# A change to a kernel

A Trainium2 kernel in raw Bass. Each change is traced through the code before it is run; then its result is given, and at the end why.

## The inputs

The reference program's inputs, by name, type and shape:

~~~text
L0_attn_hidden_states: float32 [4, 512, 256]
L0_attn_in_proj_w: float32 [1344, 256]
L0_attn_conv_w: float32 [768, 4]
L0_attn_conv_b: float32 [768]
L0_attn_dt_bias: float32 [64]
L0_attn_A_log: float32 [64]
L0_attn_D: float32 [64]
L0_attn_norm_w: float32 [512]
L0_attn_out_proj_w: float32 [256, 512]
L0_ffn_w_gate_up: float32 [2048, 256]
L0_ffn_w_proj: float32 [256, 1024]
~~~

## The kernel

This version passes the check below. Parts that the changes do not touch are left out, as marked.

~~~python
from contextlib import ExitStack
import numpy as np
import concourse.bass as bass
from concourse import mybir
F32 = mybir.dt.float32
F16 = mybir.dt.float16
BF16 = mybir.dt.bfloat16
ALU = mybir.AluOpType
ACT = mybir.ActivationFunctionType
P = 128
BATCH, SEQ, DM = 4, 512, 256
TPB = SEQ // P
TILES = BATCH * TPB
DIN, HEADS, STATE, TAPS = 512, 64, 128, 4
HD = DIN // HEADS
CONV = DIN + 2 * STATE
NCH = CONV // P
CB, CC = NCH - 2, NCH - 1
PROJ = DIN + CONV + HEADS
KT = DM // P
HID = 4 * DM
HALVES = HID // 512
HT = HID // P
GROUP = 64
EPS = 1e-5
EPS32 = float(np.finfo(np.float32).eps)
SIZES = [64, 32, 16, 8, 4, 2, 1]
LV = len(SIZES)
NSEG = LV + 1
SEG_END, SEG_START = LV - 1, LV
E_ALL, E_ONE = NSEG, NSEG + 1
ROUNDS = (NSEG + 2) // 2
XS2 = 2.0 ** 11
HS2 = 2.0 ** 10
_e = np.linspace(0.0, 1.0, 20001)[1:]
_z = _e / (2.0 + _e)
LOG1P = [float(c) for c in np.polynomial.polynomial.Polynomial.fit(_z * _z, np.log1p(_e) / _z, 5).convert().coef]
NQ = KT * 2 * HALVES + HT // 2
QR = 4
ITEMS = [[("level", l) for l in range(LV)] + [("off", 0)] * (i > 0) + [("state", 0)] * (i < TPB - 1)
         for i in range(TPB)]
FLAT = [(i, kind, l) for i in range(TPB) for kind, l in ITEMS[i]]
POOL_PRE = {1, 4}
N_ITEMS = len(FLAT)
def is_pre(kind, l):
    return kind == "state" or (kind == "level" and l < LV - 1)
def on_pool(kind, l):
    return kind == "level" and l in POOL_PRE
FIRST_OF = [sum(len(x) for x in ITEMS[:i]) for i in range(TPB + 1)]
PRE_AT = [sum(is_pre(k, l) for _, k, l in FLAT[:n]) for n in range(N_ITEMS + 1)]
PREP_AT = [sum(is_pre(k, l) and on_pool(k, l) for _, k, l in FLAT[:n]) for n in range(N_ITEMS + 1)]
PREV_AT = [PRE_AT[n] - PREP_AT[n] for n in range(N_ITEMS + 1)]
POST_AT = [sum(k != "state" for _, k, _ in FLAT[:n]) for n in range(N_ITEMS + 1)]
ST_AT = [sum(k == "state" for _, k, _ in FLAT[:n]) for n in range(N_ITEMS + 1)]
ITEM_OF_PRE = [n for n in range(N_ITEMS) if is_pre(FLAT[n][1], FLAT[n][2])]
N_PREP, N_PREV, N_POST, N_ST = PREP_AT[-1], PREV_AT[-1], POST_AT[-1], ST_AT[-1]
XR, TR = 4, 5
TURN_H, DOWN = 1, 2
GATE_UP = 3
GATE_Y, TURN_Y, MAMBA = 0, 4, 5
SIDE = 5
CB_NEXT = 6
DT_STEPS = 12
def user_before(n, ring, uses):
    if n >= ring:
        return 0, n - ring
    return 1, max(m for m in range(uses) if m % ring == n % ring)
def constants():
    k = np.arange(P)[:, None]
    r = np.arange(P)[None, :]
    seg, blk = [], []
# ... lines 72 to 79 left out
N_CONST = P * (1 + NSEG + 1 + LV)
def build(nc, x_in, wi_in, wo_in, wf_in, cw_in, cb_in, dtb_in, alog_in, d_in, nw_in, const_in, out):
    with ExitStack() as ctx:
        def sb(name, shape, dt=F32):
            return ctx.enter_context(nc.sbuf_tensor(name, shape, dt))
        def sem(name):
            return ctx.enter_context(nc.semaphore(name))
        bank = [ctx.enter_context(nc.psum_tensor(f"bank{i}", [P, 512], F32)) for i in range(8)]
        GB, UB = bank[0], bank[1]
        SCAN = [bank[2], bank[3]]
        TB = [bank[4], bank[5]]
        MB, OB = bank[6], bank[7]
# ... lines 92 to 104 left out
        def segm(k):
            return cst[:, P * (1 + k):P * (2 + k)]
# ... lines 107 to 176 left out
        def heads(ap):
            return ap.rearrange("p (h q) -> p h q", q=HD)
        def decay(t4, k):
            e = expo[:, t4, k, :] if isinstance(t4, int) else \
                expo[:, bass.ds(t4, 1), k, :].rearrange("p o h -> p (o h)")
            return spread(e)
        def at_expo(bb, k, n):
            e = expo[:, 0:TPB] if isinstance(bb, int) and bb % 2 == 0 else \
                expo[:, TPB:2 * TPB] if isinstance(bb, int) else expo[:, bass.ds((bb % 2) * TPB, TPB)]
            return e[:, :, k:k + n, :].rearrange("p i k h -> p k i h")
        def spread(ap):
            return ap.unsqueeze(2).to_broadcast([P, HEADS, HD])
        def at_tile(buf, t):
            return buf[:, t, :] if isinstance(t, int) else buf[:, bass.ds(t, 1), :].rearrange("p o n -> p (o n)")
        def at_tiles(buf, t, n):
            return buf[:, t:t + n, :] if isinstance(t, int) else buf[:, bass.ds(t, n), :]
        def tokens(buf, k, t, n):
            return buf[:, k, t:t + n] if isinstance(t, int) else buf[:, k, bass.ds(t, n)]
# ... lines 195 to 197 left out
            def bcast(v):
                return v.rearrange("(o n) -> o n", o=1).to_broadcast([P, HEADS])
# ... lines 200 to 220 left out
        def _(pe):
            mm = nc.tensor.matmul
            def front_a(bb):
                pe.wait_ge(s["ln_xn"], bb * TPB + TPB)
                for k in range(KT):
                    for i in range(TPB):
                        last = nc.tensor.transpose(TB[k][:, P * i:P * (i + 1)], xn[:, i, P * k:P * (k + 1)], ident)
                    last.then_inc(s["xnT_ps"], 1)
            def front_dt(bb):
                pe.wait_ge(s["xnT_sb"], bb * KT + KT)
                for i in range(TPB):
                    for k in range(KT):
                        last = mm(MB[:, HEADS * i:HEADS * (i + 1)], xnT[:, k, P * i:P * (i + 1)],
                                  wi[:, k, DIN + CONV:PROJ], start=k == 0, stop=k == KT - 1)
                last.then_inc(s["dt_ps"], 1)
            def front_gate(bb, i):
                if i >= 2:
                    pe.wait_ge(s["gate_silu"], bb * TPB + i - 1)
                for k in range(KT):
                    last = mm(bank[i % 2][:], xnT[:, k, P * i:P * (i + 1)], wi[:, k, 0:DIN],
                              start=k == 0, stop=k == KT - 1)
                last.then_inc(s["gate_ps"], 1)
            def channels(bb, c):
                if 2 <= c < CB:
                    pe.wait_ge(s["conv_d"], bb * NCH + c - 1)
                for k in range(KT):
                    last = mm(bank[c % 2][:], wi[:, k, DIN + P * c:DIN + P * (c + 1)], xnT[:, k, :],
                              start=k == 0, stop=k == KT - 1)
                last.then_inc(s["conv_ps"], 1)
            def back_x(bb, i):
                if i >= 2:
                    pe.wait_ge(s["xnat_sb"], bb * TPB + i - 1)
                for c in range(NCH - 2):
                    last = nc.tensor.transpose(TB[i % 2][:, P * c:P * (c + 1)], xcT[:, c, P * i:P * (i + 1)], ident)
                last.then_inc(s["xnat_ps"], 1)
            def back_b(bb):
                pe.wait_ge(s["xnat_sb"], bb * TPB + TPB - 1)
                for i in range(TPB):
                    last = nc.tensor.transpose(TB[0][:, P * i:P * (i + 1)], xcT[:, CB, P * i:P * (i + 1)], ident)
                last.then_inc(s["bnat_ps"], 1)
            def exponents(bb, rounds):
                da = da_all[:].rearrange("p i h -> p (i h)")
                for r in rounds:
                    if r >= 2:
                        pe.wait_ge(s["seg_exp"], bb * ROUNDS + r - 1)
                    for k in range(2 * r, min(2 * r + 2, NSEG + 1)):
                        n = TPB * HEADS * (k - 2 * r)
                        last = mm(TB[r % 2][:, n:n + TPB * HEADS], segm(k) if k < NSEG else ones, da,
                                  start=True, stop=True)
                    last.then_inc(s["seg_ps"], 1)
            def prepare(b, i):
                mm(OB[:, 0:P], xcT[:, CB, P * i:P * (i + 1)], xcT[:, CC, P * i:P * (i + 1)], start=True, stop=True)\
                    .then_inc(s["g_ps"], 1)
            def gate_up(b, i, q):
                if q == 1:
                    pe.wait_ge(s["ffn_h"], b * 2 * TPB + 2 * i + 1)
                for part, (dst, c0) in enumerate(((GB, 0), (UB, HALVES))):
                    n = 0
                    for half in (xhi, xlo):
                        for k in range(KT):
                            last = mm(dst[:], tokens(half, k, (b % 2) * SEQ + P * i, P), wq[:, 2 * HALVES * k + c0 + q, :],
                                      start=n == 0, stop=n == 2 * KT - 1)
                            n += 1
                last.then_inc(s["gu_ps"], 1)
            def scan_item(b, n, first):
                i, kind, l = FLAT[n]
                back, m = user_before(n, 2, N_ITEMS)
# ... lines 288 to 309 left out
                else:
                    lhs = bnat[:, i, :]
                mm(SCAN[n % 2][:], lhs, rhs, start=True, stop=True).then_inc(s["item_ps"], 1)
            def turn_h(t):
                pe.wait_ge(s["h_norm"], t + 1)
                for g in range(2):
                    for j in range(4):
                        c = 4 * g + j
                        last = nc.tensor.transpose(TB[g][:, P * j:P * (j + 1)], hn[:, P * c:P * (c + 1)], ident)
                    last.then_inc(s["hT_ps"], 1)
            def ffn_down(t):
                n = 0
                for g in range(2):
                    pe.wait_ge(s["hlo_sb"], 2 * t + g + 1)
                    for c in range(4 * g, 4 * g + 4):
                        for half in (hhiT, hloT):
                            last = mm(OB[:, 0:DM], half[:, P * c:P * (c + 1)],
                                      wq[:, KT * 2 * HALVES + c // 2, DM * (c % 2):DM * (c % 2 + 1)],
                                      start=n == 0, stop=n == 2 * HT - 1)
                            n += 1
                last.then_inc(s["ffn_ps"], 1)
            def turn_y(t):
                pe.wait_ge(s["hg_sb"], t + 1)
                for c in range(DIN // P):
                    last = nc.tensor.transpose(TB[0][:, P * c:P * (c + 1)], hg[:, P * c:P * (c + 1)], ident)
                last.then_inc(s["hgT_ps"], 1)
            def mamba_down(t):
                pe.wait_ge(s["hgT_sb"], t + 1)
                for c in range(DIN // P):
                    last = mm(MB[:, 0:DM], hgT[:, P * c:P * (c + 1)], wo[:, c, :], start=c == 0, stop=c == DIN // P - 1)
                last.then_inc(s["mamba_ps"], 1)
            def side(bb, i, j, first):
                if i == 0 and j == 0:
                    front_a(bb)
                if i == 0 and j == 1:
                    if not first:
                        pe.wait_ge(s["mamba_out"], (bb - 1) * TPB)
                    front_dt(bb)
                if i > 0 and j == 0:
                    pe.wait_ge(s["ffn_h"], ((bb - 1) * TPB + i) * 2 + 2)
                if i == 1 and j < 2:
                    front_gate(bb, 2 * j)
                    front_gate(bb, 2 * j + 1)
                if i == 1 and j == 2:
                    pe.wait_ge(s["dt_step"], (bb + 1) * DT_STEPS)
                    exponents(bb, range(2))
                if i == 1 and j == 3:
                    exponents(bb, range(2, ROUNDS))
                if i == 2:
                    channels(bb, j)
                if i == 3 and j < 2:
                    channels(bb, CB + j)
                if i == 3 and j == 2:
                    back_x(bb, 0)
                    back_x(bb, 1)
                if i == 3 and j == 3:
                    back_x(bb, 2)
                    back_x(bb, 3)
                    back_b(bb)
            def sequence(b, first, more):
                for i in range(TPB):
                    t = b * TPB + i
                    lo, hi = FIRST_OF[i], FIRST_OF[i + 1]
                    tail = i > 0 or not first
                    if i == 0:
                        pe.wait_ge(s["conv_d"], b * NCH + NCH)
                    elif i == 2 and more:
                        pe.wait_ge(s["gate_silu"], (b + 1) * TPB + TPB)
                    elif i == 3 and more:
                        pe.wait_ge(s["conv_d"], (b + 1) * NCH + NCH - 2)
                    else:
                        pe.wait_ge(s["ffn_h"], t * 2)
                    gate_up(b, i, 0)
                    for n in range(lo, hi):
                        scan_item(b, n, first)
                        if n == lo + TURN_H and tail:
                            if i == 0:
                                pe.wait_ge(s["bnat_sb"], b + 1)
                            elif i == 1 and more:
                                pe.wait_ge(s["xlo_sb"], (b + 2) * KT)
                            elif i == 2 and more:
                                pe.wait_ge(s["seg_exp"], (b + 2) * ROUNDS)
                            turn_h(t - 1)
                        if n == lo + DOWN and tail:
                            pe.wait_ge(s["g_masked"], t + 1)
                            ffn_down(t - 1)
                        if n == lo + GATE_UP:
                            gate_up(b, i, 1)
                        if n == lo + TURN_Y and tail:
                            turn_y(t - 1)
                        if n == lo + MAMBA and tail:
                            if i == 1 and more:
                                pe.wait_ge(s["dt_raw"], b + 2)
                            elif i > 1 or not first:
                                pe.wait_ge(s["mamba_out"], t - 1)
                            mamba_down(t - 1)
                        if more and n >= lo + SIDE and n - lo - SIDE < 3:
                            side(b + 1, i, n - lo - SIDE, first)
                        if n == lo + CB_NEXT and i < TPB - 1:
                            if tail:
                                pe.wait_ge(s["ffn_out"], t)
                            else:
                                pe.wait_ge(s["g_masked"], 1)
                            prepare(b, i + 1)
                    if more:
                        side(b + 1, i, 3, first)
                if more:
                    pe.wait_ge(s["ffn_out"], (b + 1) * TPB - 1)
                    pe.wait_ge(s["conv_out"], (b + 2) * NCH)
                    prepare(b + 1, 0)
            pe.wait_ge(s["const_in"], 16)
            pe.wait_ge(s["wi_in"], 16)
            front_a(0)
            front_dt(0)
            for i in range(TPB):
                front_gate(0, i)
            pe.wait_ge(s["gate_silu"], TPB)
            for c in range(NCH):
                if c == CB:
                    pe.wait_ge(s["conv_d"], NCH - 2)
                channels(0, c)
            pe.wait_ge(s["xlo_sb"], KT)
            pe.wait_ge(s["conv_out"], NCH - 2)
            for i in range(TPB):
                back_x(0, i)
            pe.wait_ge(s["conv_out"], NCH - 1)
            back_b(0)
            pe.wait_ge(s["groups_set"], 3)
# ... lines 438 to 445 left out
            pe.wait_ge(s["bnat_sb"], 1)
            pe.wait_ge(s["dt_step"], DT_STEPS)
            exponents(0, range(ROUNDS))
            pe.wait_ge(s["seg_exp"], ROUNDS)
            pe.wait_ge(s["conv_out"], NCH)
            prepare(0, 0)
            pe.wait_ge(s["q_done"], NQ)
# ... lines 453 to 460 left out
            turn_y(TILES - 1)
            pe.wait_ge(s["mamba_out"], TILES - 1)
            mamba_down(TILES - 1)
        @block.scalar
        def _(act):
            def run(out_ap, in_ap, func, name, **kw):
                nc.scalar.activation(out_ap, in_ap, func, **kw).then_inc(s[name], 1)
            def front_a(bb):
                for k in range(KT):
                    act.wait_ge(s["xnT_ps"], bb * KT + k + 1)
                    run(xnT[:, k, :], TB[k][:], ACT.Copy, "xnT_sb")
                    run(tokens(xhi, k, (bb % 2) * SEQ, SEQ), TB[k][:], ACT.Copy, "xhi_sb", scale=XS2)
            def front_dt(bb):
                act.wait_ge(s["dt_neg"], bb + 1)
                run(dexp[:], dneg[:], ACT.Exp, "dt_exp")
            def front_gate(bb, i):
                act.wait_ge(s["gate_ps"], bb * TPB + i + 1)
                run(at_tile(sgate, (bb % 2) * TPB + i), bank[i % 2][:], ACT.Silu, "gate_silu")
            def taps(bb, c):
                act.wait_ge(s["conv_ps"], bb * NCH + c + 1)
                if c >= 2:
                    act.wait_ge(s["conv_out"], bb * NCH + c - 1)
                run(ca[:, c % 2, :], bank[c % 2][:], ACT.Identity, "conv_a",
                    scale=convw[:, c, 3:4], bias=convb[:, c:c + 1])
                run(cb[:, c % 2, 1:SEQ], bank[c % 2][:, 0:SEQ - 1], ACT.Copy, "conv_b", scale=convw[:, c, 2:3])
            def conv_silu(bb, c):
                act.wait_ge(s["conv_e"], bb * NCH + c + 1)
                run(xcT[:, c, :], ca[:, c % 2, :], ACT.Silu, "conv_out")
            def back_x(bb, i):
                act.wait_ge(s["xnat_ps"], bb * TPB + i + 1)
                run(xnat[:, i, :], TB[i % 2][:], ACT.Copy, "xnat_sb")
            def back_b(bb):
                act.wait_ge(s["bnat_ps"], bb + 1)
                run(bnat[:].rearrange("p i n -> p (i n)"), TB[0][:], ACT.Copy, "bnat_sb")
            def exponents(bb, rounds):
                for r in rounds:
                    n = min(2, NSEG + 1 - 2 * r)
                    act.wait_ge(s["seg_ps"], bb * ROUNDS + r + 1)
                    run(at_expo(bb, 2 * r, n), TB[r % 2][:, 0:n * TPB * HEADS].rearrange(
                        "p (k i h) -> p k i h", i=TPB, h=HEADS), ACT.Exp, "seg_exp")
                if r == 1:
                    run(at_expo(bb, E_ONE, 1), da_all[:].unsqueeze(1), ACT.Exp, "one_exp")
            def half(b, i, q):
                t = b * TPB + i
                act.wait_ge(s["gu_ps"], t * 2 + q + 1)
                run(tf[:, q, :], GB[:], ACT.Silu, "ffn_silu", scale=1.0 / XS2)
            def norm_h(b, i):
                t = b * TPB + i
                act.wait_ge(s["ffn_h"], t * 2 + 2)
                run(hn, h, ACT.Square, "h_sumsq", accum_out=hss[:])
                act.wait_ge(s["h_sumsq"], t + 1)
                k = XS2 / HS2
                run(hv[:], hss[:], ACT.Copy, "h_var", scale=k * k / HID / XS2 ** 2, bias=EPS32 * k * k)
            def scale_h(b, i):
                t = b * TPB + i
                act.wait_ge(s["h_rstd"], t + 1)
                run(hn, h, ACT.Copy, "h_norm", scale=hr[:])
            def split_h(t):
                for g in range(2):
                    act.wait_ge(s["hT_ps"], t * 2 + g + 1)
                    run(hhiT[:, 512 * g:512 * (g + 1)], TB[g][:], ACT.Copy, "hhi_sb")
            def norm_y(t):
                act.wait_ge(s["hg_sb"], t + 1)
                run(hgT[:], hg[:], ACT.Square, "hg_sumsq", accum_out=hgss[:])
                act.wait_ge(s["hg_sumsq"], t + 1)
                run(hgv[:], hgss[:], ACT.Copy, "hg_var", scale=1.0 / DIN, bias=EPS)
            def ffn_out(t, i, behind):
                act.wait_ge(s["ffn_ps"], t + 1)
                if behind:
                    act.wait_ge(s["out_ready"], t - 1)
                run(fout[:, i % 2, :], OB[:, 0:DM], ACT.Silu, "ffn_out", scale=1.0 / HS2)
            def turn_y(t):
                act.wait_ge(s["hgT_ps"], t + 1)
                run(hgT[:], TB[0][:], ACT.Copy, "hgT_sb")
            def side(bb, i, j):
                if i == 0 and j == 0:
                    front_a(bb)
                if i == 0 and j == 2:
                    front_dt(bb)
                if i == 1 and j < 2:
                    front_gate(bb, 2 * j)
                    front_gate(bb, 2 * j + 1)
                if i == 1 and j == 2:
                    exponents(bb, range(2))
                if i == 1 and j == 3:
                    exponents(bb, range(2, ROUNDS))
                if i == 2:
                    taps(bb, j)
                    if j > 0:
                        conv_silu(bb, j - 1)
                    if j == 3:
                        conv_silu(bb, j)
                if i == 3 and j < 2:
                    taps(bb, CB + j)
                if i == 3 and j == 2:
                    conv_silu(bb, CB)
                    act.wait_ge(s["item_ps"], bb * N_ITEMS)
                    conv_silu(bb, CC)
                    act.wait_ge(s["y_init"], bb * TPB)
                    back_x(bb, 0)
                    back_x(bb, 1)
                if i == 3 and j == 3:
                    back_x(bb, 2)
                    back_x(bb, 3)
                    back_b(bb)
            def sequence(b, first, more):
                for i in range(TPB):
                    t = b * TPB + i
                    tail = i > 0 or not first
                    half(b, i, 0)
                    if tail:
                        split_h(t - 1)
                    half(b, i, 1)
                    if tail:
                        ffn_out(t - 1, i - 1, i > 2 or not first)
                        norm_y(t - 1)
                        turn_y(t - 1)
                    for j in range(4):
                        if more:
                            side(b + 1, i, j)
                        if j == 1:
                            norm_h(b, i)
                        if j == 2:
                            scale_h(b, i)
            act.wait_ge(s["small_in"], 16 * 6)
            run(aneg[:], aneg[:], ACT.Exp, "aexp")
            front_a(0)
# ... lines 588 to 598 left out
            with act.Fori(0, NQ // QR) as r:
                act.wait_ge(s["wf_in"], r * 16 + 16)
                for j in range(QR):
                    run(at_tile(wq, r * QR + j), wstage[:, j, :], ACT.Copy, "q_cast")
                    run(wabs[:, j, :], wstage[:, j, :], ACT.Abs, "q_abs")
                act.wait_ge(s["q_sum"], r * QR + QR)
            exponents(0, range(2))
            exponents(0, range(2, ROUNDS))
# ... lines 607 to 615 left out
        def _(pool):
            tt = nc.gpsimd.tensor_tensor
            def rsqrt(v, r, n_var, n_rstd, count):
                pool.wait_ge(s[n_var], count)
                tt(r, v, mhalf[:, 0:v.shape[1]], ALU.pow).then_inc(s[n_rstd], 1)
            def front_a(bb):
                rsqrt(vareps[:], rstd[:], "ln_vareps", "ln_rstd", bb + 1)
            def conv_add(bb, c):
                pool.wait_ge(s["conv_d"], bb * NCH + c + 1)
                tt(ca[:, c % 2, 1:SEQ], ca[:, c % 2, 1:SEQ], cb[:, c % 2, 1:SEQ], ALU.add).then_inc(s["conv_e"], 1)
            def pre(b, n, first):
                i, kind, l = FLAT[n]
                m = PRE_AT[n]
                if l == min(POOL_PRE):
                    pool.wait_ge(s["xdt_sb"], b * TPB + i + 1)
                    pool.wait_ge(s["seg_exp"], (b + 1) * ROUNDS)
                back, before = user_before(m, XR, N_PREV + N_PREP)
                if back == 0 or not first:
                    pool.wait_ge(s["item_ps"], (b - back) * N_ITEMS + ITEM_OF_PRE[before] + 1)
                tt(heads(src[:, m % XR, :]), heads(xdt[:, i % 2, :]), decay((b % 2) * TPB + i, l),
                   ALU.mult).then_inc(s["pre_p"], 1)
            def start_y(b, i):
                t = b * TPB + i
                pool.wait_ge(s["coef_sb"], t + 1)
                pool.wait_ge(s["xnat_sb"], t + 1)
                tt(heads(yacc[:, i % 2, :]), heads(xnat[:, i, :]), spread(coef[:, i % 2, :]),
                   ALU.mult).then_inc(s["y_init"], 1)
            def gate_y(t, i, gates):
                tt(hg[:], yacc[:, i % 2, :], at_tile(sgate, gates), ALU.mult).then_inc(s["hg_sb"], 1)
            def norm_y(t, i):
                rsqrt(hgv[:], hgr[:, i % 2:i % 2 + 1], "hg_var", "hg_rstd", t + 1)
            def join(t, i):
                pool.wait_ge(s["mamba_out"], t + 1)
                tt(at_tile(xall, t), at_tile(xall, t), fout[:, i % 2, :], ALU.add).then_inc(s["out_ready"], 1)
            def side(bb, i, j):
                if i == 2:
                    conv_add(bb, j)
                if i == 3 and j < 2:
                    conv_add(bb, CB + j)
            def sequence(b, first, more):
                for i in range(TPB):
                    t = b * TPB + i
                    lo, hi = FIRST_OF[i], FIRST_OF[i + 1]
                    tail = i > 0 or not first
                    pres = [n for n in range(lo, hi) if is_pre(*FLAT[n][1:]) and on_pool(*FLAT[n][1:])]
                    pre(b, pres.pop(0), first)
                    start_y(b, i)
                    for n in range(lo, hi):
                        kind = FLAT[n][1]
                        if pres and pres[0] <= n + 2:
                            pre(b, pres.pop(0), first)
                        if kind == "state":
                            if i > 0:
                                pool.wait_ge(s["item_ps"], b * N_ITEMS + n)
                                tt(heads(state[:]), heads(state[:]), decay((b % 2) * TPB + i, E_ALL),
                                   ALU.mult).then_inc(s["state_decay"], 1)
                        else:
                            r = POST_AT[n]
                            pool.wait_ge(s["post"], b * N_POST + r + 1)
                            if n == lo:
                                pool.wait_ge(s["y_init"], t + 1)
                            else:
                                pool.wait_ge(s["y_add"], b * N_POST + r)
                            tt(yacc[:, i % 2, :], yacc[:, i % 2, :], res[:, r % TR, :], ALU.add)\
                                .then_inc(s["y_add"], 1)
                        if n == lo + GATE_Y and tail:
                            gate_y(t - 1, i - 1, (b % 2) * TPB + i - 1 if i > 0 else ((b + 1) % 2) * TPB + TPB - 1)
                        if n == lo + TURN_Y and tail:
                            norm_y(t - 1, i - 1)
                        if n == lo + MAMBA + 2 and tail:
                            join(t - 1, i - 1)
                        if n == lo + 1 and i == 0 and more:
                            front_a(b + 1)
                        if more and n >= lo + SIDE and n - lo - SIDE < 3:
                            side(b + 1, i, n - lo - SIDE)
                        if n == lo + SIDE + 1:
                            rsqrt(hv[:], hr[:], "h_var", "h_rstd", t + 1)
                    if more:
                        side(b + 1, i, 3)
                    pool.wait_ge(s["y_add"], b * N_POST + POST_AT[hi])
            nc.gpsimd.memset(mhalf[:], -0.5).then_inc(s["mhalf_set"], 1)
            pool.wait_ge(s["mhalf_set"], 1)
            front_a(0)
            for c in range(NCH):
                conv_add(0, c)
            with pool.Fori(0, NQ // QR) as r:
                for j in range(QR):
                    c = r * QR + j
# ... lines 704 to 716 left out
        def _(dve):
            v = nc.vector
            stt = v.scalar_tensor_tensor
            def front_stats(bb):
                for i in range(TPB):
                    v.bn_stats(stats[:, i, :], at_tile(xall, bb * TPB + i)).then_inc(s["ln_stats"], 1)
            def front_var(bb):
                dve.wait_ge(s["ln_stats"], bb * TPB + TPB)
                step = [0]
                def chain(ins):
                    step[0] += 1
                    ins.then_inc(s["ln_step"], 1)
                    dve.wait_ge(s["ln_step"], bb * 6 + step[0])
                mean, gap, spread_ = meanvar[:, :, 0], meanvar[:, :, 1], meanvar[:, :, 2]
                chain(v.tensor_tensor(mean, stats[:, :, 1], stats[:, :, 4], ALU.add))
                chain(v.tensor_scalar(mean, mean, 0.5, None, ALU.mult))
                chain(v.tensor_tensor(gap, stats[:, :, 1], stats[:, :, 4], ALU.subtract))
                chain(v.tensor_tensor(gap, gap, gap, ALU.mult))
                chain(v.tensor_tensor(spread_, stats[:, :, 2], stats[:, :, 5], ALU.add))
                chain(stt(spread_, gap, DM / 4.0, spread_, ALU.mult, ALU.add))
                v.tensor_scalar(vareps[:], spread_, 1.0 / DM, EPS, ALU.mult, ALU.add).then_inc(s["ln_vareps"], 1)
            def front_xn(bb):
                dve.wait_ge(s["ln_rstd"], bb + 1)
                for i in range(TPB):
                    v.tensor_scalar(xn[:, i, :], at_tile(xall, bb * TPB + i), meanvar[:, i, 0:1], rstd[:, i:i + 1],
                                    ALU.subtract, ALU.mult).then_inc(s["ln_xn"], 1)
            def front_xlo(bb):
                for k in range(KT):
                    dve.wait_ge(s["xhi_sb"], bb * KT + k + 1)
                    stt(tokens(xlo, k, (bb % 2) * SEQ, SEQ), TB[k][:], XS2, tokens(xhi, k, (bb % 2) * SEQ, SEQ),
                        ALU.mult, ALU.subtract).then_inc(s["xlo_sb"], 1)
            def front_dt(bb):
                dve.wait_ge(s["dt_ps"], bb + 1)
                v.tensor_tensor(dtraw[:], MB[:, 0:TPB * HEADS].rearrange("p (i h) -> p i h", h=HEADS),
                                dtb[:].unsqueeze(1).to_broadcast([P, TPB, HEADS]), ALU.add).then_inc(s["dt_raw"], 1)
                dve.wait_ge(s["dt_raw"], bb + 1)
                stt(dneg[:], dtraw[:], -1.0, dtraw[:], ALU.mult, ALU.min).then_inc(s["dt_neg"], 1)
            def dt_steps(bb, k0, k1):
                dt = at_tiles(dt_all, (bb % 2) * TPB, TPB)
                steps = [
                    lambda: v.tensor_scalar(dden[:], dexp[:], 2.0, None, ALU.add),
                    lambda: v.reciprocal(dden[:], dden[:]),
                    lambda: v.tensor_tensor(dz[:], dexp[:], dden[:], ALU.mult),
                    lambda: v.tensor_tensor(dw[:], dz[:], dz[:], ALU.mult),
                    lambda: v.tensor_scalar(dacc[:], dw[:], LOG1P[5], None, ALU.mult),
                    lambda: stt(dacc[:], dacc[:], LOG1P[4], dw[:], ALU.add, ALU.mult),
                    lambda: stt(dacc[:], dacc[:], LOG1P[3], dw[:], ALU.add, ALU.mult),
                    lambda: stt(dacc[:], dacc[:], LOG1P[2], dw[:], ALU.add, ALU.mult),
                    lambda: stt(dacc[:], dacc[:], LOG1P[1], dw[:], ALU.add, ALU.mult),
                    lambda: stt(dacc[:], dacc[:], LOG1P[0], dz[:], ALU.add, ALU.mult),
                    lambda: stt(dt, dtraw[:], 0.0, dacc[:], ALU.max, ALU.add),
                    lambda: v.tensor_tensor(da_all[:], dt, aneg[:].unsqueeze(1).to_broadcast([P, TPB, HEADS]),
                                            ALU.mult),
                ]
                for k in range(k0, k1):
                    if k == 0:
                        dve.wait_ge(s["dt_exp"], bb + 1)
                    else:
                        dve.wait_ge(s["dt_step"], bb * DT_STEPS + k)
                    steps[k]().then_inc(s["dt_step"], 1)
            def conv_taps(bb, c):
                dve.wait_ge(s["conv_b"], bb * NCH + c + 1)
                for j, (tap, name) in enumerate(((1, "conv_c"), (0, "conv_d"))):
                    sh = TAPS - 1 - tap
                    stt(ca[:, c % 2, sh:SEQ], bank[c % 2][:, 0:SEQ - sh], convw[:, c, tap:tap + 1],
                        ca[:, c % 2, sh:SEQ], ALU.mult, ALU.add).then_inc(s[name], 1)
                    if j == 0:
                        dve.wait_ge(s["conv_c"], bb * NCH + c + 1)
            def prepare(b, i):
                t = b * TPB + i
                dve.wait_ge(s["xnat_sb"], t + 1)
                v.tensor_tensor(heads(xdt[:, i % 2, :]), heads(xnat[:, i, :]), spread(at_tile(dt_all, (b % 2) * TPB + i)),
                                ALU.mult).then_inc(s["xdt_sb"], 1)
                dve.wait_ge(s["g_ps"], t + 1)
                stt(gjunk[:], OB[:, 0:P], 1.0, ident, ALU.mult, ALU.mult,
                    accum_out=gdiag[:, i % 2:i % 2 + 1]).then_inc(s["g_diag"], 1)
                v.tensor_tensor(gmask[:, i % 2, :, :], OB[:, 0:P].unsqueeze(1).to_broadcast([P, LV, P]), blkm,
                                ALU.mult).then_inc(s["g_masked"], 1)
                dve.wait_ge(s["g_diag"], t + 1)
                stt(coef[:, i % 2, :], at_tile(dt_all, (b % 2) * TPB + i), gdiag[:, i % 2:i % 2 + 1], dskip[:],
                    ALU.mult, ALU.add).then_inc(s["coef_sb"], 1)
            def pre(b, n, first):
                i, kind, l = FLAT[n]
                m = PRE_AT[n]
                e = SEG_END if kind == "state" else l
                back, before = user_before(m, XR, N_PREV + N_PREP)
                if back == 0 or not first:
                    dve.wait_ge(s["item_ps"], (b - back) * N_ITEMS + ITEM_OF_PRE[before] + 1)
                v.tensor_tensor(heads(src[:, m % XR, :]), heads(xdt[:, i % 2, :]), decay((b % 2) * TPB + i, e),
                                ALU.mult).then_inc(s["pre_v"], 1)
            def half(b, i, q):
                t = b * TPB + i
                dve.wait_ge(s["ffn_silu"], t * 2 + q + 1)
                v.tensor_tensor(h[:, 512 * q:512 * (q + 1)], tf[:, q, :], UB[:], ALU.mult).then_inc(s["ffn_h"], 1)
            def split_h(t):
                for g in range(2):
                    dve.wait_ge(s["hhi_sb"], t * 2 + g + 1)
                    v.tensor_tensor(hloT[:, 512 * g:512 * (g + 1)], TB[g][:], hhiT[:, 512 * g:512 * (g + 1)],
                                    ALU.subtract).then_inc(s["hlo_sb"], 1)
            def mamba_out(t, i):
                dve.wait_ge(s["hg_rstd"], t + 1)
                dve.wait_ge(s["ffn_out"], t + 1)
                dve.wait_ge(s["mamba_ps"], t + 1)
                stt(fout[:, i % 2, :], MB[:, 0:DM], hgr[:, i % 2:i % 2 + 1], fout[:, i % 2, :],
                    ALU.mult, ALU.mult).then_inc(s["mamba_out"], 1)
            def side(bb, i, j):
                if i == 0 and j == 0:
                    front_xlo(bb)
                if i == 0 and j == 2:
                    front_dt(bb)
                if i == 2:
                    conv_taps(bb, j)
                if i == 3 and j < 2:
                    conv_taps(bb, CB + j)
            def sequence(b, first, more):
                for i in range(TPB):
                    t = b * TPB + i
                    lo, hi = FIRST_OF[i], FIRST_OF[i + 1]
                    tail = i > 0 or not first
                    pres = [n for n in range(lo, hi) if is_pre(*FLAT[n][1:]) and not on_pool(*FLAT[n][1:])]
                    dve.wait_ge(s["xdt_sb"], t + 1)
                    if i == 0:
                        dve.wait_ge(s["seg_exp"], (b + 1) * ROUNDS)
                        dve.wait_ge(s["one_exp"], b + 1)
                    while pres and pres[0] <= lo + 2:
                        pre(b, pres.pop(0), first)
                    if more and i == 0:
                        front_stats(b + 1)
                    if tail:
                        dve.wait_ge(s["h_norm"], t)
                    half(b, i, 0)
                    for n in range(lo, hi):
                        kind, l = FLAT[n][1:]
                        if pres and pres[0] <= n + 2:
                            pre(b, pres.pop(0), first)
                        dve.wait_ge(s["item_ps"], b * N_ITEMS + n + 1)
                        if kind == "state" and i == 0:
                            v.tensor_copy(state[:], SCAN[n % 2][:]).then_inc(s["state_new"], 1)
                        elif kind == "state":
                            dve.wait_ge(s["state_decay"], b * (N_ST - 1) + i)
                            v.tensor_tensor(state[:], SCAN[n % 2][:], state[:], ALU.add).then_inc(s["state_new"], 1)
                        else:
                            e = SEG_START if kind == "off" else (E_ONE if l == LV - 1 else l)
                            r = POST_AT[n]
                            back, before = user_before(r, TR, N_POST)
                            if back == 0 or not first:
                                dve.wait_ge(s["y_add"], (b - back) * N_POST + before + 1)
                            v.tensor_tensor(heads(res[:, r % TR, :]), heads(SCAN[n % 2][:]),
                                            decay((b % 2) * TPB + i, e), ALU.mult).then_inc(s["post"], 1)
                        if n == lo + TURN_H and tail:
                            split_h(t - 1)
                        if n == lo and i == 0 and more:
                            front_var(b + 1)
                        if n == lo + GATE_UP:
                            half(b, i, 1)
                        if n == lo + GATE_UP and i == 0 and more:
                            front_xn(b + 1)
                        if more and n >= lo + SIDE and n - lo - SIDE < 3:
                            side(b + 1, i, n - lo - SIDE)
                        if n == lo + MAMBA + 1 and tail:
                            mamba_out(t - 1, i - 1)
                        if more and i == 1 and n < lo + 5:
                            dt_steps(b + 1, 2 + 2 * (n - lo), 4 + 2 * (n - lo))
                        if n == lo + CB_NEXT and i < TPB - 1:
                            prepare(b, i + 1)
                    if more:
                        side(b + 1, i, 3)
                    if more and i == 0:
                        dt_steps(b + 1, 0, 2)
                if more:
                    prepare(b + 1, 0)
            dve.wait_ge(s["x0_in"], 16)
            front_stats(0)
            front_var(0)
            front_xn(0)
            front_xlo(0)
# ... lines 893 to 906 left out
            def quant_rest(c, j):
                dve.wait_ge(s["q_hat"], c + 1)
                v.tensor_tensor(wpos[:, j, :], wpos[:, j, :], at_tile(wq, c), ALU.subtract).then_inc(s["q_diff"], 1)
                dve.wait_ge(s["q_diff"], c + 1)
                v.tensor_tensor(at_tile(wq, c), at_tile(wq, c), wpos[:, j, :], ALU.add).then_inc(s["q_done"], 1)
            def quant_signs(c, j):
                dve.wait_ge(s["q_sum"], c + 1)
                v.tensor_scalar(wscale[:, j, :], SCAN[j % 2][:], 1.0 / GROUP, 1e-8, ALU.mult, ALU.max)\
                    .then_inc(s["q_scale"], 1)
                dve.wait_ge(s["q_scale"], c + 1)
                stt(wpos[:, j, :], wscale[:, j, :], above, at_tile(wq, c), ALU.mult, ALU.is_lt)\
                    .then_inc(s["q_pos"], 1)
                stt(wneg[:, j, :], wscale[:, j, :], -above, at_tile(wq, c), ALU.mult, ALU.is_gt)\
                    .then_inc(s["q_neg"], 1)
# ... lines 921 to 939 left out
def kernel(**inputs):
# ... lines 941 to 961 left out
    for name, v in arrays.items():
        v = np.ascontiguousarray(v)
        maps[f"in_{name}"] = v
        aps.append(nc.dram_tensor(f"in_{name}", v.shape, mybir.dt.from_np(v.dtype), kind="ExternalInput").ap())
    o = nc.dram_tensor("out_0", (BATCH * SEQ, DM), F32, kind="ExternalOutput").ap()
# ... lines 967 to 970 left out
~~~

## The check

Each version is built for the chip and then run in the instruction-level simulator with its race detector on. The run must end, and the outputs must be finite and agree with the reference within bounds. A version can fail by a data race, a semaphore race, a deadlock, NaN or inf, wrong values, a read of memory that it has not written, or a refusal by the build. The simulator fills memory that was never written with NaN and refuses most reads of bytes that still belong to an earlier tile.

## Change 1, to the kernel above

~~~diff
--- before.py
+++ after.py
@@ -30,6 +30,7 @@
 SEG_END, SEG_START = LV - 1, LV
 E_ALL, E_ONE = NSEG, NSEG + 1
 ROUNDS = (NSEG + 2) // 2
+DECAYS = range(2), range(2, ROUNDS)
 XS2 = 2.0 ** 11
 HS2 = 2.0 ** 10
 _e = np.linspace(0.0, 1.0, 20001)[1:]
@@ -55,11 +56,17 @@
 ITEM_OF_PRE = [n for n in range(N_ITEMS) if is_pre(FLAT[n][1], FLAT[n][2])]
 N_PREP, N_PREV, N_POST, N_ST = PREP_AT[-1], PREV_AT[-1], POST_AT[-1], ST_AT[-1]
 XR, TR = 4, 5
-TURN_H, DOWN = 1, 2
-GATE_UP = 3
-GATE_Y, TURN_Y, MAMBA = 0, 4, 5
-SIDE = 5
-CB_NEXT = 6
+TURN_H, DOWN = 1, 3
+GATE_UP = 2
+TURN_Y, MAMBA = 4, 5
+CB_NEXT = 5
+SIDE, SHARES = 4, 5
+FRONT = {(0, 1): [("turn_x", 0)], (0, 2): [("dt", 0), ("gate", 0)], (0, 3): [("gate", 1)],
+         (0, 4): [("gate", 2), ("gate", 3)],
+         (1, 0): [("conv", 0)], (1, 1): [("conv", 1)], (1, 3): [("decays", 0)], (1, 4): [("decays", 1)],
+         (2, 0): [("conv", 2)], (2, 1): [("conv", 3)], (2, 3): [("conv", 4)],
+         (3, 0): [("conv", 5)], (3, 1): [("back_x", 0)], (3, 2): [("back_x", 1)], (3, 3): [("back_x", 2)],
+         (3, 4): [("back_x", 3), ("back_b", 0)]}
 DT_STEPS = 12
 def user_before(n, ring, uses):
     if n >= ring:
@@ -339,33 +346,29 @@
                     last = mm(MB[:, 0:DM], hgT[:, P * c:P * (c + 1)], wo[:, c, :], start=c == 0, stop=c == DIN // P - 1)
                 last.then_inc(s["mamba_ps"], 1)
             def side(bb, i, j, first):
-                if i == 0 and j == 0:
-                    front_a(bb)
-                if i == 0 and j == 1:
-                    if not first:
-                        pe.wait_ge(s["mamba_out"], (bb - 1) * TPB)
-                    front_dt(bb)
                 if i > 0 and j == 0:
                     pe.wait_ge(s["ffn_h"], ((bb - 1) * TPB + i) * 2 + 2)
-                if i == 1 and j < 2:
-                    front_gate(bb, 2 * j)
-                    front_gate(bb, 2 * j + 1)
-                if i == 1 and j == 2:
-                    pe.wait_ge(s["dt_step"], (bb + 1) * DT_STEPS)
-                    exponents(bb, range(2))
-                if i == 1 and j == 3:
-                    exponents(bb, range(2, ROUNDS))
-                if i == 2:
-                    channels(bb, j)
-                if i == 3 and j < 2:
-                    channels(bb, CB + j)
-                if i == 3 and j == 2:
-                    back_x(bb, 0)
-                    back_x(bb, 1)
-                if i == 3 and j == 3:
-                    back_x(bb, 2)
-                    back_x(bb, 3)
-                    back_b(bb)
+                for part, k in FRONT.get((i, j), []):
+                    if part == "turn_x":
+                        front_a(bb)
+                    elif part == "dt":
+                        if not first:
+                            pe.wait_ge(s["mamba_out"], (bb - 1) * TPB)
+                        front_dt(bb)
+                    elif part == "gate":
+                        if k == 0:
+                            pe.wait_ge(s["ffn_h"], (bb - 1) * TPB * 2 + 2)
+                        front_gate(bb, k)
+                    elif part == "conv":
+                        channels(bb, k)
+                    elif part == "decays":
+                        if k == 0:
+                            pe.wait_ge(s["dt_step"], (bb + 1) * DT_STEPS)
+                        exponents(bb, DECAYS[k])
+                    elif part == "back_x":
+                        back_x(bb, k)
+                    elif part == "back_b":
+                        back_b(bb)
             def sequence(b, first, more):
                 for i in range(TPB):
                     t = b * TPB + i
@@ -373,10 +376,10 @@
                     tail = i > 0 or not first
                     if i == 0:
                         pe.wait_ge(s["conv_d"], b * NCH + NCH)
-                    elif i == 2 and more:
+                    elif i == 1 and more:
                         pe.wait_ge(s["gate_silu"], (b + 1) * TPB + TPB)
-                    elif i == 3 and more:
-                        pe.wait_ge(s["conv_d"], (b + 1) * NCH + NCH - 2)
+                    elif more:
+                        pe.wait_ge(s["conv_d"], (b + 1) * NCH + (2 if i == 2 else CC))
                     else:
                         pe.wait_ge(s["ffn_h"], t * 2)
                     gate_up(b, i, 0)
@@ -403,7 +406,7 @@
                             elif i > 1 or not first:
                                 pe.wait_ge(s["mamba_out"], t - 1)
                             mamba_down(t - 1)
-                        if more and n >= lo + SIDE and n - lo - SIDE < 3:
+                        if more and 0 <= n - lo - SIDE < SHARES - 1:
                             side(b + 1, i, n - lo - SIDE, first)
                         if n == lo + CB_NEXT and i < TPB - 1:
                             if tail:
@@ -412,7 +415,7 @@
                                 pe.wait_ge(s["g_masked"], 1)
                             prepare(b, i + 1)
                     if more:
-                        side(b + 1, i, 3, first)
+                        side(b + 1, i, SHARES - 1, first)
                 if more:
                     pe.wait_ge(s["ffn_out"], (b + 1) * TPB - 1)
                     pe.wait_ge(s["conv_out"], (b + 2) * NCH)
@@ -533,36 +536,28 @@
                 act.wait_ge(s["hgT_ps"], t + 1)
                 run(hgT[:], TB[0][:], ACT.Copy, "hgT_sb")
             def side(bb, i, j):
-                if i == 0 and j == 0:
-                    front_a(bb)
-                if i == 0 and j == 2:
-                    front_dt(bb)
-                if i == 1 and j < 2:
-                    front_gate(bb, 2 * j)
-                    front_gate(bb, 2 * j + 1)
-                if i == 1 and j == 2:
-                    exponents(bb, range(2))
-                if i == 1 and j == 3:
-                    exponents(bb, range(2, ROUNDS))
-                if i == 2:
-                    taps(bb, j)
-                    if j > 0:
-                        conv_silu(bb, j - 1)
-                    if j == 3:
-                        conv_silu(bb, j)
-                if i == 3 and j < 2:
-                    taps(bb, CB + j)
-                if i == 3 and j == 2:
-                    conv_silu(bb, CB)
-                    act.wait_ge(s["item_ps"], bb * N_ITEMS)
-                    conv_silu(bb, CC)
-                    act.wait_ge(s["y_init"], bb * TPB)
-                    back_x(bb, 0)
-                    back_x(bb, 1)
-                if i == 3 and j == 3:
-                    back_x(bb, 2)
-                    back_x(bb, 3)
-                    back_b(bb)
+                for part, k in FRONT.get((i, j), []):
+                    if part == "turn_x":
+                        front_a(bb)
+                    elif part == "gate":
+                        front_gate(bb, k)
+                    elif part == "conv":
+                        taps(bb, k)
+                    elif part == "decays":
+                        exponents(bb, DECAYS[k])
+                    elif part == "back_x":
+                        if k == 0:
+                            act.wait_ge(s["y_init"], bb * TPB)
+                        back_x(bb, k)
+                    elif part == "back_b":
+                        back_b(bb)
+                    if part == "gate" and k == 1:
+                        front_dt(bb)
+                for part, k in FRONT.get((i, j - 1), []):
+                    if part == "conv":
+                        if k == CC:
+                            act.wait_ge(s["item_ps"], bb * N_ITEMS)
+                        conv_silu(bb, k)
             def sequence(b, first, more):
                 for i in range(TPB):
                     t = b * TPB + i
@@ -575,7 +570,7 @@
                         ffn_out(t - 1, i - 1, i > 2 or not first)
                         norm_y(t - 1)
                         turn_y(t - 1)
-                    for j in range(4):
+                    for j in range(SHARES):
                         if more:
                             side(b + 1, i, j)
                         if j == 1:
@@ -648,10 +643,9 @@
                 pool.wait_ge(s["mamba_out"], t + 1)
                 tt(at_tile(xall, t), at_tile(xall, t), fout[:, i % 2, :], ALU.add).then_inc(s["out_ready"], 1)
             def side(bb, i, j):
-                if i == 2:
-                    conv_add(bb, j)
-                if i == 3 and j < 2:
-                    conv_add(bb, CB + j)
+                for part, k in FRONT.get((i, j), []):
+                    if part == "conv":
+                        conv_add(bb, k)
             def sequence(b, first, more):
                 for i in range(TPB):
                     t = b * TPB + i
@@ -678,7 +672,7 @@
                                 pool.wait_ge(s["y_add"], b * N_POST + r)
                             tt(yacc[:, i % 2, :], yacc[:, i % 2, :], res[:, r % TR, :], ALU.add)\
                                 .then_inc(s["y_add"], 1)
-                        if n == lo + GATE_Y and tail:
+                        if n == lo and tail:
                             gate_y(t - 1, i - 1, (b % 2) * TPB + i - 1 if i > 0 else ((b + 1) % 2) * TPB + TPB - 1)
                         if n == lo + TURN_Y and tail:
                             norm_y(t - 1, i - 1)
@@ -686,12 +680,12 @@
                             join(t - 1, i - 1)
                         if n == lo + 1 and i == 0 and more:
                             front_a(b + 1)
-                        if more and n >= lo + SIDE and n - lo - SIDE < 3:
+                        if more and 0 <= n - lo - SIDE < SHARES - 1:
                             side(b + 1, i, n - lo - SIDE)
                         if n == lo + SIDE + 1:
                             rsqrt(hv[:], hr[:], "h_var", "h_rstd", t + 1)
                     if more:
-                        side(b + 1, i, 3)
+                        side(b + 1, i, SHARES - 1)
                     pool.wait_ge(s["y_add"], b * N_POST + POST_AT[hi])
             nc.gpsimd.memset(mhalf[:], -0.5).then_inc(s["mhalf_set"], 1)
             pool.wait_ge(s["mhalf_set"], 1)
@@ -820,14 +814,13 @@
                 stt(fout[:, i % 2, :], MB[:, 0:DM], hgr[:, i % 2:i % 2 + 1], fout[:, i % 2, :],
                     ALU.mult, ALU.mult).then_inc(s["mamba_out"], 1)
             def side(bb, i, j):
-                if i == 0 and j == 0:
-                    front_xlo(bb)
-                if i == 0 and j == 2:
-                    front_dt(bb)
-                if i == 2:
-                    conv_taps(bb, j)
-                if i == 3 and j < 2:
-                    conv_taps(bb, CB + j)
+                for part, k in FRONT.get((i, j), []):
+                    if part == "turn_x":
+                        front_xlo(bb)
+                    elif part == "dt":
+                        front_dt(bb)
+                    elif part == "conv":
+                        conv_taps(bb, k)
             def sequence(b, first, more):
                 for i in range(TPB):
                     t = b * TPB + i
@@ -842,9 +835,6 @@
                         pre(b, pres.pop(0), first)
                     if more and i == 0:
                         front_stats(b + 1)
-                    if tail:
-                        dve.wait_ge(s["h_norm"], t)
-                    half(b, i, 0)
                     for n in range(lo, hi):
                         kind, l = FLAT[n][1:]
                         if pres and pres[0] <= n + 2:
@@ -863,24 +853,28 @@
                                 dve.wait_ge(s["y_add"], (b - back) * N_POST + before + 1)
                             v.tensor_tensor(heads(res[:, r % TR, :]), heads(SCAN[n % 2][:]),
                                             decay((b % 2) * TPB + i, e), ALU.mult).then_inc(s["post"], 1)
-                        if n == lo + TURN_H and tail:
+                        if n == lo:
+                            if tail:
+                                dve.wait_ge(s["h_norm"], t)
+                            half(b, i, 0)
+                        if n == lo + TURN_H + 1 and tail:
                             split_h(t - 1)
                         if n == lo and i == 0 and more:
                             front_var(b + 1)
-                        if n == lo + GATE_UP:
+                        if n == lo + GATE_UP + 1:
                             half(b, i, 1)
                         if n == lo + GATE_UP and i == 0 and more:
                             front_xn(b + 1)
-                        if more and n >= lo + SIDE and n - lo - SIDE < 3:
-                            side(b + 1, i, n - lo - SIDE)
                         if n == lo + MAMBA + 1 and tail:
                             mamba_out(t - 1, i - 1)
+                        if more and 0 <= n - lo - SIDE < SHARES - 1:
+                            side(b + 1, i, n - lo - SIDE)
                         if more and i == 1 and n < lo + 5:
                             dt_steps(b + 1, 2 + 2 * (n - lo), 4 + 2 * (n - lo))
-                        if n == lo + CB_NEXT and i < TPB - 1:
+                        if n == lo + CB_NEXT + 1 and i < TPB - 1:
                             prepare(b, i + 1)
                     if more:
-                        side(b + 1, i, 3)
+                        side(b + 1, i, SHARES - 1)
                     if more and i == 0:
                         dt_steps(b + 1, 0, 2)
                 if more:
~~~

### Trace

1. The diff in order.
   - Constants: `DECAYS`, `FRONT`, `SHARES = 5`, `SIDE = 4`. `DOWN` 2 to 3, `GATE_UP` 3 to 2, `CB_NEXT` 6 to 5; `GATE_Y` goes.
   - PE `side`: table-driven. Gates move to tile 0 and conv 0/1 to tile 1 (banks 0/1); exponents and `back_x` shift (TB); conv 4 moves to tile 2.
   - PE `sequence`: new waits before `gate_up(b, i, 0)`.
   - ACT `side`: silus follow one share after their taps; `front_dt` follows gate 1; the `item_ps` wait moves to share (3,1).
   - Pool: `conv_add` by table; `rsqrt(hv)` now at lo+5.
   - DVE: `half` 0 at lo, `split_h` at lo+2, `half` 1 at lo+3, `front_xn` at lo+2; `mamba_out` before `side`; `prepare` stays at lo+6.

2. Share counts. ITEMS have 8, 9, 9, 8 entries, so FIRST_OF is 0, 8, 17, 26, 34. `0 <= n - lo - SIDE < SHARES - 1` gives shares 0..3 at lo+4..lo+7, and share 4 runs after the loop. Even the 8-item tiles contain lo+7. ACT runs `range(SHARES)`. Each FRONT entry is met once per engine. The silu lookup at `j - 1` reaches each conv, since none sits in share 4.

3. Banks 0/1, tile 0: does gate 0 overwrite GB/UB before they are read? For k=0 PE waits `ffn_h >= (bb-1)*TPB*2+2`, which is 2t+2 at tile 0. Half 1 has read UB, after ACT read GB. Gates 2 and 3 wait for `gate_silu`. Tile 1's `gate_up` waits for all four silus. Closed by these waits.

4. Banks 0/1, tiles 1 to 3. Convs 0/1 follow the share-0 wait `((bb-1)*TPB+i)*2+2`. Tile 2's `gate_up` waits `conv_d >= (b+1)*NCH+2`, so convs 0 and 1 are done; tile 3's waits for +5, convs 0..4. Conv 5 then follows tile 3's `ffn_h` wait, and next tile 0 waits for all six. `conv_d` also implies ACT's reads, because `conv_taps` waits for `conv_b`.

5. Conv 4 looks exposed: `if 2 <= c < CB` gives no wait for c=4, and it now shares tile 2 with conv 2, both on bank 0. Can PE reach it before DVE finishes conv 2?
   - PE issues conv 2 at n=21, conv 3 at 22, conv 4 at 24, after `scan_item(24)`.
   - Item 24 uses SCAN[0], last used by item 22. `back, m = user_before(n, 2, N_ITEMS)` names that user.
   - DVE posts item 22 at n=22, after `side(..., 0)` at n=21 ran `conv_taps(2)`. The Trainium skill's PSUM page states that VectorE's queue is strict FIFO.
   - So waiting for item 22's post covers both conv-2 taps and, through `conv_b`, ACT's read.

   The wait itself lies in the left-out part of `scan_item`. The SCAN reuse needs it in any version, and the printed `user_before` call points at it. Narrow, but ordered on that reading.

6. xcT has one buffer. Does silu 4 in share (2,4) overwrite B while batch b needs it? The last printed reader is `prepare(b, 3)`, on PE at n=22. Silu 4 needs `conv_e`, hence `conv_d`, hence the conv-4 matmul at n=24. The TensorE page states matmuls complete in program order, so that read is finished. C (silu 5) waits `item_ps >= bb*N_ITEMS`, all 34 items of each finished batch. Channels 0..3 were last read by the previous batch's `back_x`, whose `xnat_ps` ACT has waited on.

7. Can that `item_ps` wait deadlock? It now precedes tile 3's `norm_h`, so Pool stalls at lo+5 on `h_var`. PE needs item lo+7, hence DVE's post of lo+5. Its res slot was released five posts back; Pool has done y_add through lo+5 before `rsqrt`. Levels 1 and 4 are already prepared. PE's `back_x` 0 and 1 wait for no copy; `back_x(2)`, which does, follows item lo+7. `conv_add(5)` ran at lo+4. ACT therefore proceeds and releases Pool.

8. TB banks.
   - Tile 0: `front_a` at lo+5 follows `mamba_down`, which waits `hgT_sb`, freeing TB[0]; `ffn_down` at lo+3 waited both `hlo_sb`, freeing TB[1]. In the first batch `seg_exp >= 5` frees both.
   - Tile 1: `turn_h` waits `xlo_sb`. Exponents at lo+7 come after mamba; tile 2's `turn_h` waits every `seg_exp`.
   - Tile 3: `back_x(0)` is at lo+5 after mamba, `back_x(2)` waits `xnat_sb` +1, `back_x(3)` +2, `back_b` +3.

   Its xcT inputs were written before ACT's tile-3 half, whose result PE awaited through `ffn_h`.

9. MB and tile 0's order. `mamba_down` is at lo+5; `front_dt` at lo+6 waits `mamba_out >= (bb-1)*TPB`. DVE produces that at lo+6 before its own `front_dt`; needing only item lo+6, already issued, and `hg_rstd` from Pool lo+4. Reversing those DVE calls would have cycled; the diff moved them into the safe order. ACT reads `dneg` after gate 1, and DVE's `dt_steps(0, 2)` comes at tile end.

10. sgate: silus in tile 0 reuse the slots of batch b-1, including index 3, which Pool's `gate_y` reads at tile 0. ACT's `norm_y(t-1)` has already waited `hg_sb >= t`, so that multiply is complete.

11. The half/turn order. PE: gate 0, turn_h at lo+1, gate 1 at lo+2 after `ffn_h >= 2t+1`, down at lo+3. ACT: half, split, half. DVE: lo, lo+2, lo+3. The orders agree. `half` 0 still waits `h_norm`. `front_var` at lo feeds Pool at lo+1, then `front_xn` at lo+2; PE needs it at lo+5.

12. OB: PE `prepare` at lo+5 waits `ffn_out >= t`, or `g_masked >= 1` on the first tile. The following `ffn_down` waits `g_masked`. DVE's matching call at lo+6 follows.

13. Remaining buffers. `taps` waits the silu two convs back: taps 4 needs +3, silu 2, already issued. xnat's overwrite waits `y_init`, which follows `coef_sb` and so the xdt read. bnat follows the `item_ps` wait on ACT. DECAYS[0] ends at r=1, so `one_exp` runs once. No operand kind is new.

14. No fault was established. The riskiest new access is conv 4 on bank 0, without its own wait, closed by item 24's SCAN reuse after DVE's FIFO post of item 22. Second is the earlier `item_ps` wait, which step 7 lets through. The forecast is a pass, with a leftover chance of a race at conv 4.

Verdict before the run: it passes the check (chance of passing: 83 in 100).

### Result

The version passed the check.

## Why change 1 passed

A near version deadlocked:

~~~text
DeadlockException: Deadlock detected!
simulate(): machine quiescent with 7 timeline(s) still parked — deadlock:
  Core 0: PE waits for DVE, DVE waits for PE.
  The program has branches, so an instruction said to be still to come may never run.
  Core 0: PE is stuck at I-4842 (FusedRegOps, just before kernel.py:240): mamba_out (Sem184) is 3 and must be >= 4. DVE I-4013 (TensorScalarPtr, kernel.py:814) would add 1, but comes 3 instructions after I-4007, where DVE is stuck; 8 more instructions would add to it.
[cut]
~~~

From that version to this one:

~~~diff
--- before.py
+++ after.py
@@ -866,8 +866,8 @@
                         if n == lo + GATE_UP and i == 0 and more:
                             front_xn(b + 1)
+                        if n == lo + MAMBA + 1 and tail:
+                            mamba_out(t - 1, i - 1)
                         if more and 0 <= n - lo - SIDE < SHARES - 1:
                             side(b + 1, i, n - lo - SIDE)
-                        if n == lo + MAMBA + 1 and tail:
-                            mamba_out(t - 1, i - 1)
                         if more and i == 1 and n < lo + 5:
                             dt_steps(b + 1, 2 + 2 * (n - lo), 4 + 2 * (n - lo))
~~~

The most breakable place is share 2 of tile 0, at `n == lo + 6`. `FRONT` puts `("dt", 0)` at `(0, 2)`, so PE waits there for `mamba_out >= (bb - 1) * TPB` before `front_dt(bb)` overwrites MB. DVE's `front_dt` waits for the resulting `dt_ps`. `mamba_out(t - 1, i - 1)` is also due at `n == lo + MAMBA + 1`, again lo+6. On one in-order queue the increment PE needs must come before DVE's wait on PE. The printed order, `mamba_out` then `side`, does that; this rule comes from the code.

The near version has the two swapped. PE sits at `mamba_out ... is 3 and must be >= 4`: with bb=2 the bound is 4, and the missing increment is `mamba_out(3, ...)`, issued in batch 1, tile 0. DVE I-4013, which would add it, stands behind I-4007, likely `front_dt`'s wait on `dt_ps` (the message as printed does not name that semaphore). The first batch escapes: `first` skips PE's wait and `tail` is false.

The kernel before the change also called `side` before `mamba_out`, but DVE ran `front_dt` at `j == 2` with `SIDE = 5`, at lo+7, one item after `mamba_out`.

On a chip. No chip run of this version is shown, and a pass in the simulator leaves that open.

The trace in hindsight. The forecast was right, and step 9 decided it: it predicted that reversing the two DVE calls would cycle, which the near run shows. One claim in step 9 is false: "needing only item lo+6, already issued, and `hg_rstd`". `mamba_out` also waits for `ffn_out` and `mamba_ps`, and DVE's post before it waits for a `y_add`; PE's `mamba_down` at lo+5 and ACT's `ffn_out` before its shares supply the first two. Step 14 ranked conv 4 and the `item_ps` wait as riskiest and did not rank step 9's order. Step 5 rested on the left-out wait in `scan_item`; the pass settles that doubt, and step 7's, for the simulator.

To carry over. When a table moves work between shares, list for each engine the calls that land on the same item, and check that each engine increments what its partner waits for before it waits for work that the partner issues behind that wait, in the first batch whose guards make the wait real.
